# A change to a kernel

A Trainium2 kernel in raw Bass. Each change is traced through the code before it is run; then its result is given, and at the end why.

## The inputs

The reference program's inputs, by name, type and shape:

~~~text
L0_attn_x: float32 [4, 512, 128]
L0_attn_Wq: float32 [128, 128]
L0_attn_bq: float32 [128]
L0_attn_Wk: float32 [128, 128]
L0_attn_bk: float32 [128]
L0_attn_Wv: float32 [128, 128]
L0_attn_bv: float32 [128]
L0_attn_Wo: float32 [128, 128]
L0_attn_bo: float32 [128]
L0_ffn_W_r: float32 [128, 128]
L0_ffn_W_k: float32 [128, 128]
L0_ffn_W_v: float32 [128, 128]
L0_ffn_mu_r: float32 [128]
L0_ffn_mu_k: float32 [128]
L0_c: float32 [4, 128]
L0_wmod: float32 [128, 768]
~~~

## The kernel

This version passes the check below. Parts that the changes do not touch are left out, as marked.

~~~python
import struct
from contextlib import ExitStack
import concourse.bass as bass
from concourse import mybir
F32 = mybir.dt.float32
BF16 = mybir.dt.bfloat16
ACT = mybir.ActivationFunctionType
ALU = mybir.AluOpType
AX = mybir.AxisListType
P = 128
EPS = 1e-5
GATE_FLOOR = 0.25
MASKED = -1e30
ONES = struct.unpack("<f", struct.pack("<I", 0x3F803F80))[0]
def adaln_block(nc, x, Wq, bq, Wk, bk, Wv, bv, Wo, bo, W_r, W_k, W_v, mu_r, mu_k, c, wmod, out):
    B, S, E = x.shape
    D = 8
    NT = S // P
    BLK = 64
    NB = S // BLK
    REACH = P // BLK
    WIN = 2 * REACH + 1
    PAIRS = E // D // 2
    GP = 4
    NG = PAIRS // GP
    NGROUPS = B * NG
    STEPS = NGROUPS * NB
    PARTS = 3
    PRODUCTS = [(0, 0), (0, 1), (0, 2), (1, 0), (1, 1), (2, 0)]
    MAX_ROW = len(PRODUCTS)
    VW = 32
    RING = 4
    LAG = 1
    UNITS = GP * NB // 2
    WARM = 20, 7, 5, 42
    WARM_BETWEEN = 2
    WARM_ROWS = 3
    OPENING = UNITS - 1
    CAUGHT_UP = [[(UNITS - 1, UNITS), (UNITS + 1,)], [(UNITS + 2,), (UNITS + 3,)], [(UNITS + 6,), (UNITS + 7,)]]
    BETWEEN = UNITS + 4, UNITS + 5
    assert E == P and S % P == 0 and NG * GP == PAIRS and GP * VW == P
    STATS, DEVIATION, NORMAL, NORMAL_END, TURN, Q, K, V, Q_END, K_END = range(10)
    PREPARE_AT = {2: [9, 11, 12, 13, 14, 15, 16, 17, 17, 18], 3: [15, 16, 19, 20, 22, 23, 24, 25, 26, 27]}
    (COLUMNS, SPREAD, SIZE, FLOOR, SPREAD_END, SIZE_END, FLOOR_END, BIAS, TURN_WEIGHTS, GATED, FOLD, FOLD_END) = range(12)
    GATES_AT = [2, 3, 4, 5, 6, 7, 8, 9, 9, 15, 28, 29]
    OUT_TURN, OUT, STATS2, DEVIATION2, NORMAL2, NORMAL2_END, TURN2, MIX_GATE, MIX_KEY, GATE, KEY, SQUARE, VALUE, SUM = range(14)
    FINISH_AT = {0: [20, 21, 22, 23, 24, 24, 27, 28, 31, 30, 33, 33, 35, 36],
                 1: [36, 37, 38, 39, 40, 40, 43, 44, 47, 46, 49, 49, 52, 53],
                 2: [51, 53, 55, 55, 56, 56, 57, 58, 58, 60, 61, 61, 63, 64]}
    MOVES_AT = {1: [(1, Q, 1), (2, K, 1), (3, Q_END, 1), (4, K_END, 1)],
                2: [(15, Q, 0), (16, K, 0), (18, Q_END, 0), (19, K_END, 0), (20, Q, 1), (21, K, 1), (22, Q_END, 1), (23, K_END, 1)],
                3: [(24, Q, 0), (25, K, 0), (27, Q_END, 0), (28, K_END, 0), (29, Q, 1), (30, K, 1), (31, Q_END, 1), (32, K_END, 1)]}
    COPIES_AT = {2: 9, 3: 23}
    ROWS_FROM = 3 * P
    HALF = NT // 2
    FINISHES = [(0, 0, NT), (1, 0, NT), (2, 0, NT), (3, 0, HALF), (3, HALF, NT)]
    HURRIED = B - 2
    TAIL = [(3, OUT_TURN), (3, OUT), (4, OUT_TURN), (3, STATS2), (3, DEVIATION2), (4, OUT), (4, STATS2), (4, DEVIATION2),
            (3, NORMAL2), (3, TURN2), (4, NORMAL2), (3, GATE), (4, TURN2), (3, KEY), (3, SQUARE), (4, GATE), (4, KEY),
            (4, SQUARE), (3, VALUE), (3, SUM), (4, VALUE), (4, SUM)]
    WARM_END = {(4, OUT): 14, (3, TURN2): 4}
    TILES_TO = [NT, 2 * NT, 3 * NT, 3 * NT + HALF, 4 * NT]
    ctx = ExitStack()
    with ctx:
        def sb(name, shape, dt=F32):
            return ctx.enter_context(nc.sbuf_tensor(name, shape, dt))
        def sem(name):
            return ctx.enter_context(nc.semaphore(name))
        pe, dve, act, pool, sp = nc.tensor, nc.vector, nc.scalar, nc.gpsimd, nc.sync
        xt = sb("xt", [P, B * NT, E])
        w_in = sb("w_in", [P, 7, E])
# ... lines 72 to 125 left out
        ps = ctx.enter_context(nc.psum_tensor("ps", [P, 4, 2, 512], F32))
# ... lines 127 to 134 left out
        MIX, SMALL, COPIES = 4 * 16, 5 * 16, 4 * 16
        MOVES = len(PRODUCTS) * 16
        OUTS = len(FINISHES) * 16
        slot_full = [sem(f"slot_full{n}") for n in range(4)]
        PLACE = {}
# ... lines 140 to 161 left out
        def full(*key):
            slot, bank, count = PLACE[key]
            return slot_full[slot], count
        def bank_of(*key):
            slot, bank, count = PLACE[key]
            return ps[:, slot, bank, :]
        def slot_of(*key):
            return ps[:, PLACE[key][0], :, :]
        def window(i):
            lo, hi = max(i - REACH, 0), min(i + REACH + 1, NB)
            return lo, hi, BLK * (lo - i + REACH), BLK * (hi - i + REACH)
        def group(n):
            return divmod(n, NG)
        def max_units(s, half):
            if s < len(CAUGHT_UP):
                return list(CAUGHT_UP[s][half])
            return [u for u in (UNITS + 4 + 2 * (s - 1) + half,) if u < NGROUPS * UNITS]
        def split_at(s):
            return [(n, h) for n in range(1, NGROUPS) for h in range(2) if s == NB * (n - 1) + 3 + 4 * h]
        def turned_at(s, half):
            return [(n, h) for n, h in split_at(s - 1) if half == ((n, h) == (NGROUPS - 1, 1))]
        def opening_at(q):
            return {2: [TURN], 5: [V], 11: [Q], 12: [K]}.get(q, [])
        def preparing_at(s):
            return [(1, Q_END)] * (s == 0) + [(1, K_END)] * (s == 1) + [(b, stage) for b, steps in PREPARE_AT.items() for stage, at in enumerate(steps) if s == at]
        def moving_at(s):
            return [(b, stage, g) for b, moves in MOVES_AT.items() for at, stage, g in moves if s == at]
        def gating_at(s):
            return [stage for stage, at in enumerate(GATES_AT) if s == at]
        def finishing_at(s):
            return [(f, stage) for f, steps in FINISH_AT.items() for stage, at in enumerate(steps) if s == at]
        def normalised_at(s):
            found = [(n, 0, NT) for n in range(NGROUPS - 1) if s == NB * (n + 1) + 2]
            return found + [(NGROUPS - 1, 0, HALF)] * (s == STEPS - 1)
        def ended_at(s):
            n, i = divmod(s, NB)
            if n == NGROUPS - 1 and i == NB // 2 - 1 + REACH:
                return [(n, 0, HALF)]
            return [(n, HALF if n == NGROUPS - 1 else 0, NT)] * (i == NB - 1)
        FULL_HIGH = slice(1, WIN, WIN - 2), slice(0, 3, 2)
        LOW_HIGH = slice(0, WIN, WIN - 1), slice(1, 3)
        LOW_FULL = slice(0, WIN - 1, WIN - 2), slice(1, 4, 2)
        LOW, HIGH = (slice(0, 1), slice(1, 2)), (slice(WIN - 1, WIN), slice(2, 3))
        def edges(i):
            return HIGH if i < REACH else LOW if i >= NB - REACH else LOW_HIGH
        def words(t):
            return t.rearrange("p a s -> p (a s)").bitcast(F32)
        def first_norm(b):
            if b == 1:
                return mean_var1[:, :, :], rstd1[:, :], xn1[:, :, :]
            return mean_var[:, 0, :, :], rstd[:, 0, :], xn[:, 0, :, :]
        def pe_program():
            held, filled_to, units, spare = {}, [0] * 4, [1], [0]
# ... lines 215 to 222 left out
            def unit(*key):
                slot = units[0] % 3
                units[0] += 1
                return ps[:, slot, :, :], place(key, slot, (0, 1))
            def bank(*key, at=(3, 0), roomy=False):
                slot, n = divmod(spare[0] % 6, 2) if roomy else at
                spare[0] += roomy
                return ps[:, slot, n, :], place(key, slot, (n,))
            def keep_warm(times, to):
                for t in range(times):
                    pe.transpose(to[:, 0:P], identF[:, :], identF[:, :])
            def turn_first(b, at=(3, 0)):
                pe.wait_ge(xn_set, NT * (b + 1))
                to, filled = bank("xnT", b, at=at)
                for t in range(NT):
                    e = pe.transpose(to[:, t * P:(t + 1) * P], first_norm(b)[2][:, t, :], identF[:, :])
                e.then_inc(filled)
            def project(b, k, at=(3, 0)):
                if k == 0:
                    pe.wait_ge(hT_set, b + 1)
# ... lines 243 to 245 left out
                pe.matmul(to, wqk[:, k, :], hT[:, b % 2, :], start=True, stop=True).then_inc(filled)
            def project_v(b, at=(3, 0)):
                if b == 0:
                    pe.wait_ge(v_w_in, 16)
# ... lines 250 to 256 left out
            def prepare(b, stage):
                if stage == TURN:
                    turn_first(b)
                elif stage in (Q, K):
                    project(b, stage - Q, at=(3, 1) if (b, stage) == (1, K) else (3, 0))
                elif stage == V:
                    project_v(b)
# ... lines 264 to 269 left out
            def max_scores(q):
                n, u = divmod(q, UNITS)
                b, g = group(n)
                i2, pp = divmod(u, GP)
                if q == 0:
                    pe.wait_ge(band_set, 6)
                    pe.wait_ge(identB_set, 1)
                if u == 0:
                    pe.wait_ge(q_in[b][g], MOVES)
                    pe.wait_ge(k_in[b][g], MOVES)
                    if b:
                        pe.wait_ge(copied_in[b], COPIES)
                to, filled = unit("max", q)
                if 2 < q < OPENING and not opening_at(q):
                    keep_warm(WARM_BETWEEN, to[:, 0, 3 * P:4 * P])
                for j in range(2):
                    i = 2 * i2 + j
                    for m in range(2):
                        masked_in_place(to, m, j, FULL_HIGH if i == 0 else LOW_FULL if i == NB - 1 else edges(i))
                for j in range(2):
                    i = 2 * i2 + j
                    lo, hi, c0, c1 = window(i)
                    for m in range(2):
                        half_rows = slice(BLK * m, BLK * (m + 1))
                        e = pe.matmul(to[BLK * j:BLK * (j + 1), m, c0:c1],
                                      q_ops[b][half_rows, GP * g + pp, BLK * i:BLK * (i + 1)],
                                      k_ops[b][half_rows, GP * g + pp, BLK * lo:BLK * hi], start=False, stop=True,
                                      skip_group_check=True)
                e.then_inc(filled)
            def turn_maxima(n, h, to):
                pe.wait_ge(parts_set, 2 * n + h + 1)
                return pe.transpose(to[0:2 * PARTS * GP * NB // 4, 0:P // 2].bitcast(BF16),
                                    max_parts[:, h, :, :, :, :].rearrange("p i m c a -> p (i m c a)"), identB[:, :])
            def exp_scores(s, half):
                n, i = divmod(s, NB)
                b, g = group(n)
                lo, hi, c0, c1 = window(i)
                for blk in range(NB // 2):
                    if half == 0 and i == max(2 * blk - REACH, 0):
                        pe.wait_ge(max_in[n][blk], 16)
                to, filled = unit("exp", s, half)
                for j in range(2):
                    for m in range(2):
                        masked_in_place(to, m, j, edges(i))
                for j in range(2):
                    for m in range(2):
                        half_rows = slice(BLK * m, BLK * (m + 1))
                        e = pe.matmul(to[BLK * j:BLK * (j + 1), m, c0:c1],
                                      k_ops[b][half_rows, GP * g + 2 * half + j, BLK * i:BLK * (i + 1)],
                                      q_ops[b][half_rows, GP * g + 2 * half + j, BLK * lo:BLK * hi], start=False, stop=True,
                                      skip_group_check=True)
                for n, h in turned_at(s, half):
                    e = turn_maxima(n, h, to[:, 0, ROWS_FROM:])
                    PLACE["rows", n, h] = PLACE["exp", s, half]
                e.then_inc(filled)
            def weighted_sums(s):
                n, i = divmod(s, NB)
                b, g = group(n)
                lo, hi, c0, c1 = window(i)
                pe.wait_ge(probs_set, 2 * (s + 1))
                if i == 0:
                    if g == 0:
                        pe.wait_ge(v1_set, b + 1)
                        if b == 0:
                            pe.wait_ge(hi_set, 6)
                    if n:
                        pe.wait_ge(sums_out, n)
                if n == NGROUPS - 1 and i == NB // 2 + REACH:
                    pe.wait_ge(sums_out, NGROUPS)
                for pp in range(GP):
                    e = pe.matmul(ps_sum[VW * pp:VW * (pp + 1), BLK * lo:BLK * hi], vals[b][:, i, GP * g + pp, :],
                                  probs[:, s % RING, pp, c0:c1], start=(i == 0), stop=(i == NB - 1),
                                  skip_group_check=True)
                e.then_inc(pv_done)
            def normalise(n, t0, t1):
                pe.wait_ge(sums_out, n + 1 + (t0 > 0))
                to, filled = bank("sums", n, t0, roomy=t0 > 0)
                for t in range(t0, t1):
                    e = pe.transpose(to[:, t * P:(t + 1) * P], sums_T[:, n % 2, t * P:(t + 1) * P], identF[:, :])
                e.then_inc(filled)
            def gate(stage):
                if stage == COLUMNS:
                    pe.wait_ge(wmod_rest_in, 16)
                    to, filled = bank("mod2")
                    for k, j in enumerate((3, 4)):
                        e = pe.matmul(to[:, k * B:(k + 1) * B], wmod_sb[:, j * E:(j + 1) * E], siluT[:, :], start=True, stop=True)
                    e.then_inc(filled)
                elif stage in (SPREAD, SPREAD_END):
                    k = (stage - SPREAD) // (SPREAD_END - SPREAD)
                    to, filled = bank("gates", k)
                    for t in range(2):
                        b = 2 * k + t
                        e = pe.matmul(to[:, t * 2 * E:(t + 1) * 2 * E], siluT[:, b:b + 1].to_broadcast([P, P]),
                                      wmod_sb[:, :].rearrange("p (k e) -> p k e", k=6)[:, 2::3, :], start=True, stop=True)
                    e.then_inc(filled)
                elif stage == TURN_WEIGHTS:
                    pe.wait_ge(mix_in, MIX)
                    to, filled = bank("mixes")
                    for k in range(3):
                        e = pe.transpose(to[:, k * E:(k + 1) * E], w_in[:, 4 + k, :], identF[:, :])
                    e.then_inc(filled)
            def finish(f, stage):
                b, t0, t1 = FINISHES[f]
                if stage == OUT_TURN:
                    pe.wait_ge(o_set, NG * b + NG + (t0 > 0))
                    to, filled = bank("o", f, roomy=b == B - 1)
                    for t in range(t0, t1):
                        e = pe.transpose(to[:, t * P:(t + 1) * P], o_tok[:, t, :], identF[:, :])
                    e.then_inc(filled)
                elif stage == OUT:
                    pe.wait_ge(oT_set, f + 1)
                    if f == 0:
                        pe.wait_ge(gated_set, 2)
                    to, filled = bank("wo", f, roomy=b == B - 1)
                    for t in range(t0, t1):
                        e = pe.matmul(to[:, t * P:(t + 1) * P], o_T[:, t * P:(t + 1) * P], wo_gated[:, b, :],
                                      start=True, stop=True)
                    e.then_inc(filled)
                elif stage == TURN2:
                    pe.wait_ge(xn2_set, TILES_TO[f])
                    to, filled = bank("xn2T", f, roomy=b == B - 1)
                    for t in range(t0, t1):
                        e = pe.transpose(to[:, t * P:(t + 1) * P], xn[:, 1, t, :], identF[:, :])
                    e.then_inc(filled)
                elif stage == GATE:
                    pe.wait_ge(h2_set, f + 1)
                    if f == 0:
                        pe.wait_ge(wT_set, 3)
                    if b < B - 1:
                        pe.wait_ge(mixed_set, 2 * f + 1)
                    else:
                        pe.wait_ge(wT_set, 7)
                    to, filled = bank("r", f, roomy=b == B - 1)
                    for t in range(t0, t1):
                        if b < B - 1:
                            e = pe.matmul(to[:, t * P:(t + 1) * P], mixed[:, 0, t * P:(t + 1) * P], wT[:, 5, :],
                                          start=True, stop=True)
                        for before in range(2 if b == B - 1 else 0):
                            e = pe.matmul(to[:, t * P:(t + 1) * P], h2[:, 1 - before + t * P:1 - before + (t + 1) * P],
                                          wT[:, before, :], start=before == 0, stop=before == 1, skip_group_check=True)
                    e.then_inc(filled)
                elif stage == KEY:
                    if b < B - 1:
                        pe.wait_ge(mixed_set, 2 * f + 2)
                    to, filled = bank("k2", f, roomy=b == B - 1)
                    if b < B - 1:
                        e = pe.matmul(to, wT[:, 6, :], mixed[:, 1, :], start=True, stop=True)
                    for before in range(2 if b == B - 1 else 0):
                        e = pe.matmul(to[:, P * t0:P * t1], wT[:, 2 + before, :], h2[:, 1 - before + P * t0:1 - before + P * t1],
                                      start=before == 0, stop=before == 1)
                    e.then_inc(filled)
                elif stage == VALUE:
                    pe.wait_ge(sq_set, f + 1)
                    to, filled = bank("v2", f, roomy=b == B - 1)
                    for t in range(t0, t1):
                        e = pe.matmul(to[:, t * P:(t + 1) * P], k_sq[:, t * P:(t + 1) * P], wv_gated[:, b, :],
                                      start=True, stop=True)
                    e.then_inc(filled)
# ... lines 428 to 450 left out
            def first_rows(h):
                to, filled = bank("rows", 0, h)
                turn_maxima(0, h, to[:, ROWS_FROM:]).then_inc(filled)
# ... lines 454 to 459 left out
            for s in range(STEPS + LAG):
                if s == REACH:
                    for q in BETWEEN:
                        max_scores(q)
                    pe.wait_ge(rows_out, 2)
                    keep_warm(WARM_ROWS, ps[:, 3, 0, :])
                if s < STEPS:
                    exp_scores(s, 0)
                if s == 1:
                    first_rows(1)
                for q in max_units(s, 0):
                    max_scores(q)
                if s < STEPS:
                    exp_scores(s, 1)
                for b, stage in preparing_at(s):
                    prepare(b, stage)
                for stage in gating_at(s):
                    gate(stage)
                for f, stage in finishing_at(s):
                    finish(f, stage)
                for n, t0, t1 in normalised_at(s):
                    normalise(n, t0, t1)
                for q in max_units(s, 1):
                    max_scores(q)
                if s >= LAG:
                    weighted_sums(s - LAG)
            finish(*TAIL[0])
            normalise(NGROUPS - 1, HALF, NT)
            for f, stage in TAIL[1:]:
                finish(f, stage)
                keep_warm(WARM_END.get((f, stage), 0), ps_sum)
        def act_program():
            def modulated(b):
                if b == 0:
                    act.wait_ge(modT_set, 2)
                elif b >= 2:
                    act.wait_ge(*full("v", b - 2))
                act.wait_ge(*full("xnT", b))
                act.activation(hT[:, b % 2, :], bank_of("xnT", b), ACT.Identity, bias=modT[:, 0, b:b + 1],
                               scale=modT[:, 1, b:b + 1]).then_inc(hT_set)
            def split_first(b, k):
                if k == 0 and b == 0:
                    act.wait_ge(cols_set, 2)
                if k == 0 and b:
                    act.wait_ge(rest_set, 2 * b)
                if k == 0 and b == 1:
                    act.wait_ge(lo_set, 2)
                if k == 0 and b >= 2:
                    for g in range(NG):
                        act.wait_ge(q_in[b - 2][g], MOVES)
# ... lines 510 to 515 left out
            def split_second(b, k):
                act.wait_ge(rest_set, 2 * b + k + 1)
                act.copy(qk_parts_of[b % 2][:, k, 1, :], qk_rest[:, k, :]).then_inc(mid_set)
# ... lines 519 to 526 left out
            def prepare(b, stage):
                if stage == TURN:
                    modulated(b)
                elif stage in (Q, K):
                    split_first(b, stage - Q)
                elif stage == V:
                    values(b)
                elif stage in (Q_END, K_END):
                    split_second(b, stage - Q_END)
            def move_maxima(n, h):
                if n:
                    for blk in (2 * h, 2 * h + 1):
                        act.wait_ge(max_in[n - 1][blk], 16)
                act.wait_ge(*full("rows", n, h))
                act.copy(max_rows[:, h, :], bank_of("rows", n, h)[0:2 * PARTS * GP * NB // 4, ROWS_FROM:ROWS_FROM + P // 2].bitcast(BF16)).then_inc(rows_out)
            def exp_scores(s, half):
                lo, hi, c0, c1 = window(s % NB)
                if s >= RING and half == 0:
                    act.wait_ge(pv_done, s - RING + 1)
                act.wait_ge(*full("exp", s, half))
                act.activation(probs[:, s % RING, half::2, c0:c1], slot_of("exp", s, half)[:, :, c0:c1], ACT.Exp).then_inc(probs_set)
            def sums(n, t0, t1, s):
                if n >= 2:
                    act.wait_ge(*full("sums", n - 2, 0))
                act.wait_ge(pv_done, s + 1)
                act.copy(sums_T[:, n % 2, P * t0:P * t1], ps_sum[:, P * t0:P * t1]).then_inc(sums_out)
            def gate(stage):
                if stage == TURN_WEIGHTS:
                    act.wait_ge(cols_set, 5)
                    act.wait_ge(*full("mixes"))
                    act.copy(wT[:, 4, :], bank_of("mixes")[:, 2 * E:3 * E]).then_inc(wT_set)
                    for k in range(2):
                        act.copy(wT[:, 5 + k, :], bank_of("mixes")[:, k * E:(k + 1) * E]).then_inc(wT_set)
                elif stage in (FOLD, FOLD_END):
                    k = (stage - FOLD) // (FOLD_END - FOLD)
                    act.wait_ge(wT_set, 3)
                    for before in range(2):
                        act.activation(wT[:, 2 * k + before, :], wT[:, 5 + k, :], ACT.Identity,
                                       scale=cols[:, 3 + k + 2 * before:4 + k + 2 * before]).then_inc(wT_set)
            def finish(f, stage):
                b, t0, t1 = FINISHES[f]
                ts, columns = slice(t0, t1), slice(P * t0, P * t1)
                before = min(f - 1, 2)
                if stage == OUT_TURN:
                    if f:
                        act.wait_ge(*full("wo", before))
                    act.wait_ge(*full("o", f))
                    act.activation(o_T[:, columns], bank_of("o", f)[:, columns], ACT.Identity, bias=cols[:, 2:3],
                                   scale=2.0).then_inc(oT_set)
                elif stage == TURN2:
                    if f == 0:
                        act.wait_ge(h2_zero, 1)
                        act.wait_ge(mod2_set, 2)
                    else:
                        act.wait_ge(mixed_set, 2 * min(f, B - 1))
                    act.wait_ge(*full("xn2T", f))
                    act.activation(h2[:, 1 + P * t0:1 + P * t1], bank_of("xn2T", f)[:, columns], ACT.Identity,
                                   bias=modT[:, 2, b:b + 1], scale=modT[:, 3, b:b + 1]).then_inc(h2_set)
                elif stage == GATE:
                    if f:
                        act.wait_ge(y_set, before + 1)
                    act.wait_ge(*full("r", f))
                    act.activation(gate_r[:, ts, :].rearrange("p t e -> p (t e)"), bank_of("r", f)[:, columns], ACT.Tanh,
                                   scale=0.5).then_inc(r_set)
                elif stage == KEY:
                    if f:
                        act.wait_ge(x2_set, before + 1)
                    act.wait_ge(*full("k2", f))
                    act.activation(k_relu[:, columns], bank_of("k2", f)[:, columns], ACT.Relu).then_inc(relu_set)
                elif stage == SQUARE:
                    if f:
                        act.wait_ge(*full("v2", before))
                    act.wait_ge(relu_set, f + 1)
                    act.square(k_sq[:, columns], k_relu[:, columns]).then_inc(sq_set)
# ... lines 601 to 611 left out
            split_first(0, 0)
            split_first(0, 1)
            split_second(0, 0)
            split_second(0, 1)
            values(0)
            act.copy(vals[1][:, :, :, :].rearrange("p i h w -> p (i h w)"),
                     zero_col.to_broadcast([P, NB * PAIRS * VW])).then_inc(vals1_cleared)
            for q in range(OPENING):
                for stage in opening_at(q):
                    prepare(1, stage)
                if q == UNITS // 2:
                    move_maxima(0, 0)
                    place_maxima(act, 0, 0)
            for s in range(STEPS + LAG + 1):
                if s < STEPS:
                    exp_scores(s, 0)
                if s == 1:
                    move_maxima(0, 1)
                    place_maxima(act, 0, 1)
                for n, h in turned_at(s, 0):
                    move_maxima(n, h)
                for n, t0, t1 in ended_at(s - LAG - 1) if s > LAG else []:
                    if t1 == NT:
                        sums(n, t0, t1, s - LAG - 1)
                if s < STEPS:
                    exp_scores(s, 1)
                for n, h in turned_at(s, 1):
                    move_maxima(n, h)
                for b, stage in preparing_at(s):
                    prepare(b, stage)
                for stage in gating_at(s):
                    gate(stage)
                for f, stage in finishing_at(s):
                    finish(f, stage)
            for f, stage in TAIL:
                finish(f, stage)
        def dve_program():
            steps = [0]
            def step(instruction):
                instruction.then_inc(dve_steps)
                steps[0] += 1
            def deviation(source, at, u, mv, made):
                for t, tile in zip(at, source):
                    step(dve.bn_stats(stats[:, u, t, :], xt[:, tile, :]))
                dve.wait_ge(dve_steps, steps[0])
                for t in at:
                    dve.bn_aggr(mv[:, t, :], stats[:, u, t, :]).then_inc(made)
            def first_deviation(b, t0, t1):
# ... lines 660 to 665 left out
                deviation(range(NT * b + t0, NT * b + t1), range(t0, t1), 0, mv, var_set)
            def normal(tiles, at, mv, rs, to, made):
                for t, tile in zip(at, tiles):
                    dve.tensor_scalar(to[:, t, :], xt[:, tile, :], mv[:, t, 0:1], rs[:, t:t + 1],
                                      ALU.subtract, ALU.mult).then_inc(made)
            def first_normal(b):
                dve.wait_ge(rstd_set, b + 1)
                mv, rs, to = first_norm(b)
                normal(range(NT * b, NT * (b + 1)), range(NT), mv, rs, to, xn_set)
            def rest_of(k):
                dve.wait_ge(hi_set, k + 1)
                dve.scalar_tensor_tensor(qk_rest[:, k, :], bank_of("qk", 0, k), cols[:, k:k + 1],
                                         qk_parts_of[0][:, k, 0, :], ALU.add, ALU.subtract).then_inc(rest_set)
            def low_of(k):
                dve.wait_ge(mid_set, k + 1)
                dve.tensor_tensor(qk_parts_of[0][:, k, 2, :], qk_rest[:, k, :], qk_parts_of[0][:, k, 1, :],
                                  ALU.subtract).then_inc(lo_set)
            def values(b):
                dve.wait_ge(v0_set, b + 1)
                dve.tensor_copy(vals[b][BLK:P, :, :, 16:16 + D],
                                bank_of("v", b)[BLK:P, :].rearrange("p (i h d) -> p i h d", i=NB, d=D)).then_inc(v1_set)
            def prepare(b, stage):
                if stage in (STATS, DEVIATION):
                    first_deviation(b, HALF * (stage - STATS), HALF * (stage - STATS + 1))
# ... lines 690 to 701 left out
            def sums(n, t0, t1, s):
                dve.wait_ge(*full("sums", n - 2, 0))
                dve.wait_ge(pv_done, s + 1)
                dve.tensor_copy(sums_T[:, n % 2, P * t0:P * t1], ps_sum[:, P * t0:P * t1]).then_inc(sums_out)
            def normalise(n, t0, t1):
                b, g = group(n)
                ts, nt = slice(t0, t1), t1 - t0
                if n and g == 0:
                    dve.wait_ge(*full("o", b - 1))
                dve.wait_ge(*full("sums", n, t0))
                turned = bank_of("sums", n, t0)[:, P * t0:P * t1].rearrange("p (t h w) -> p t h w", t=nt, w=16)
                step(dve.reciprocal(inv[:, n % 2, ts, :], turned[:, :, :, D]))
                dve.wait_ge(dve_steps, steps[0])
                dst = o_tok[:, ts, :].rearrange("p t (g h d) -> p t g h d", g=NG, d=D)[:, :, g, :, :]
                dve.tensor_tensor(dst, turned[:, :, :, 0:D],
                                  inv[:, n % 2, ts, :].unsqueeze(3).to_broadcast([P, nt, 2 * GP, D]), ALU.mult).then_inc(o_set)
            def gate(stage):
                if stage == COLUMNS:
                    dve.wait_ge(*full("mod2"))
                    made = bank_of("mod2")[:, 0:2 * B].rearrange("p (k b) -> p k b", k=2)
                    dve.tensor_copy(modT[:, 2:3, :], made[:, 0:1, :]).then_inc(mod2_set)
                    dve.tensor_scalar(modT[:, 3:4, :], made[:, 1:2, :], 1.0, None, ALU.add).then_inc(mod2_set)
                elif stage in (SPREAD, SPREAD_END):
                    k = (stage - SPREAD) // (SPREAD_END - SPREAD)
                    dve.wait_ge(*full("gates", k))
                    dve.tensor_scalar(g_sign[:, k, :], bank_of("gates", k), 0.0, 0.5, ALU.is_ge, ALU.subtract).then_inc(g_set)
                elif stage in (SIZE, SIZE_END):
                    k = (stage - SIZE) // (SIZE_END - SIZE)
                    dve.wait_ge(g_set, 2 * k + 1)
                    dve.scalar_tensor_tensor(g_size[:, k, :], g_sign[:, k, :], 2.0, bank_of("gates", k), ALU.mult, ALU.mult).then_inc(g_set)
                elif stage in (FLOOR, FLOOR_END):
                    k = (stage - FLOOR) // (FLOOR_END - FLOOR)
                    dve.wait_ge(g_set, 2 * k + 2)
                    dve.scalar_tensor_tensor(g_size[:, k, :], g_size[:, k, :], GATE_FLOOR, g_sign[:, k, :], ALU.max, ALU.mult).then_inc(gates_set)
            def finish(f, stage):
                b, t0, t1 = FINISHES[f]
                ts, columns = slice(t0, t1), slice(P * t0, P * t1)
                hurried, before = b >= HURRIED, min(f - 1, 2)
                xb = xt[:, NT * b + t0:NT * b + t1, :]
                if stage == OUT:
                    dve.wait_ge(biased, b + 1)
                    dve.wait_ge(*full("wo", f))
                    dve.tensor_tensor(xb, bank_of("wo", f)[:, columns].rearrange("p (t e) -> p t e", e=E), xb,
                                      ALU.add).then_inc(x1_set)
                elif stage == STATS2:
                    if f:
                        dve.wait_ge(rstd2_set, before + 1)
                        dve.wait_ge(xn2_set, TILES_TO[before])
                    dve.wait_ge(x1_set, f + 1)
                    end = t1 if hurried else HALF
                    deviation(range(NT * b + t0, NT * b + end), range(t0, end), 1, mean_var[:, 1, :, :], var2_set)
                elif stage == DEVIATION2 and not hurried:
                    deviation(range(NT * b + HALF, NT * b + t1), range(HALF, t1), 1, mean_var[:, 1, :, :], var2_set)
                elif stage == NORMAL2 and hurried:
                    dve.wait_ge(*full("xn2T", before))
                    dve.wait_ge(rstd2_set, f + 1)
                    normal(range(NT * b + t0, NT * b + t1), range(t0, t1), mean_var[:, 1, :, :], rstd[:, 1, :], xn[:, 1, :, :], xn2_set)
                elif stage == MIX_GATE and b == HURRIED:
                    dve.wait_ge(*full("v2", f - 1))
                    dve.wait_ge(h2_set, f + 1)
                    dve.tensor_tensor(h2_diff[:, :], h2[:, 0:S], h2[:, 1:1 + S], ALU.subtract).then_inc(diff_set)
                    dve.wait_ge(*full("k2", f - 1))
                    dve.wait_ge(diff_set, f + 1)
                    for k in range(2):
                        dve.scalar_tensor_tensor(mixed[:, k, :], h2_diff[:, :], cols[:, 5 + k:6 + k], h2[:, 1:1 + S],
                                                 ALU.mult, ALU.add).then_inc(mixed_set)
                elif stage == VALUE:
                    if f:
                        dve.wait_ge(x2_set, before + 1)
                    dve.wait_ge(*full("v2", f))
                    dve.scalar_tensor_tensor(y2[:, ts, :].rearrange("p t e -> p (t e)"),
                                             gate_r[:, ts, :].rearrange("p t e -> p (t e)"), 1.0, bank_of("v2", f)[:, columns],
                                             ALU.add, ALU.mult).then_inc(y_set)
                elif stage == SUM and hurried:
                    dve.wait_ge(y_set, f + 1)
                    dve.tensor_tensor(xb, xb, y2[:, ts, :], ALU.add).then_inc(x2_set)
# ... lines 778 to 835 left out
        def pool_program():
            steps = [0]
            def step(instruction):
                instruction.then_inc(pool_steps)
                steps[0] += 1
            def inverse_deviation(to, variance, made):
                step(pool.tensor_scalar(to, variance, EPS, None, ALU.add))
                pool.wait_ge(pool_steps, steps[0])
                pool.tensor_tensor(to, to, minus_half[:, 0:to.shape[1]], ALU.pow).then_inc(made)
            def normal(u, b, t0, t1, made):
                for t in range(t0, t1):
                    pool.tensor_scalar(xn[:, u, t, :], xt[:, NT * b + t, :], mean_var[:, u, t, 0:1], rstd[:, u, t:t + 1],
                                       ALU.subtract, ALU.mult).then_inc(made)
            def rest_of(b, k):
                pool.wait_ge(hi_set, 4 * b + 2 * k)
                pool.tensor_tensor(qk_rest[:, k, :], qk32[:, k, :], qk_parts_of[b % 2][:, k, 0, :],
                                   ALU.subtract).then_inc(rest_set)
            def low_of(b, k):
                pool.wait_ge(mid_set, 2 * b + k + 1)
                pool.tensor_tensor(qk_parts_of[b % 2][:, k, 2, :], qk_rest[:, k, :], qk_parts_of[b % 2][:, k, 1, :],
                                   ALU.subtract).then_inc(lo_set)
            def first_inverse(b):
                pool.wait_ge(var_set, NT * (b + 1))
                mv, rs, to = first_norm(b)
                inverse_deviation(rs, mv[:, :, 1], rstd_set)
            def prepare(b, stage):
                if stage == DEVIATION:
                    first_inverse(b)
                elif stage == NORMAL:
                    pool.wait_ge(rstd_set, b + 1)
                    pool.wait_ge(*full("xnT", 0 if b == 2 else b - 1))
                    normal(0, b, 0, HALF, xn_set)
                elif stage == NORMAL_END:
                    normal(0, b, HALF, NT, xn_set)
                elif stage in (Q, K):
                    rest_of(b, stage - Q)
                elif stage in (Q_END, K_END):
                    low_of(b, stage - Q_END)
            def split_maxima(n, h):
                nm, rest = neg_max[:, n % 2, h, :, :, :], max_rest[:, h, :, :, :]
                parts = [max_parts[:, h, :, :, part, :] for part in range(PARTS)]
                if n:
                    pool.wait_ge(*full("rows", n - 1, h))
                pool.wait_ge(neg_max_set, UNITS * n + UNITS // 2 * (h + 1))
                step(pool.tensor_copy(parts[0], nm))
                pool.wait_ge(pool_steps, steps[0])
                step(pool.tensor_tensor(rest, nm, parts[0], ALU.subtract))
                pool.wait_ge(pool_steps, steps[0])
                step(pool.tensor_copy(parts[1], rest))
                pool.wait_ge(pool_steps, steps[0])
                pool.tensor_tensor(parts[2], rest, parts[1], ALU.subtract).then_inc(parts_set)
            def clear_vals(b):
                if b == 1:
                    pool.wait_ge(vals1_cleared, 1)
                else:
                    pool.memset(vals[b][:, :, :, :], 0.0).then_inc(vals_cleared)
                    pool.wait_ge(vals_cleared, b + 1 - (b > 0))
                for m in range(2):
                    if m:
                        pool.wait_ge(vals_set, 2 * b + 1)
                    pool.memset(vals[b][BLK * m:BLK * (m + 1), :, :, 16 * m + D:16 * m + D + 1], 1.0).then_inc(vals_set)
                pool.wait_ge(vals_set, 2 * b + 2)
            def gate(stage):
                if stage == BIAS:
                    pool.wait_ge(bo_in, 16)
                    pool.wait_ge(gates_set, 2)
                    pool.tensor_scalar(bo_rows[:, :], bo_rows[:, :], 2.0, None, ALU.mult).then_inc(gates_set)
                    pool.wait_ge(gates_set, 3)
                    pool.tensor_tensor(bo_gated[:, :, :], gates[:, :, 0, :], bo_rows[:, :].unsqueeze(1).to_broadcast([P, B, E]),
                                       ALU.mult).then_inc(bo_set)
                elif stage == GATED:
                    pool.wait_ge(wT_set, 1)
                    pool.wait_ge(mix_in, MIX)
                    pool.tensor_tensor(wo_gated[:, :, :], gates[:, :, 0, :], w_in[:, 3, :].unsqueeze(1).to_broadcast([P, B, E]),
                                       ALU.mult).then_inc(gated_set)
                    pool.tensor_tensor(wv_gated[:, :, :], gates[:, :, 1, :], wT[:, 4, :].unsqueeze(1).to_broadcast([P, B, E]),
                                       ALU.mult).then_inc(gated_set)
            def add_bias(b):
                xb = xt[:, NT * b:NT * (b + 1), :]
                pool.wait_ge(xn_set, NT * (b + 1))
                pool.wait_ge(bo_set, 1)
                pool.tensor_tensor(xb, xb, bo_gated[:, b, :].unsqueeze(1).to_broadcast([P, NT, E]), ALU.add).then_inc(biased)
# ... lines 918 to 929 left out
            def finish(f, stage):
                b, t0, t1 = FINISHES[f]
                hurried, before = b >= HURRIED, min(f - 1, 2)
                xb = xt[:, NT * b:NT * (b + 1), :]
                if stage == OUT_TURN and b < B - 1:
                    add_bias(b)
                elif stage == DEVIATION2:
                    if f:
                        pool.wait_ge(xn2_set, TILES_TO[before])
                    pool.wait_ge(var2_set, TILES_TO[f])
                    inverse_deviation(rstd[:, 1, t0:t1], mean_var[:, 1, t0:t1, 1], rstd2_set)
                elif stage == NORMAL2 and not hurried:
                    pool.wait_ge(rstd2_set, f + 1)
                    if f:
                        pool.wait_ge(*full("xn2T", f - 1))
                    normal(1, b, 0, HALF, xn2_set)
                elif stage == NORMAL2_END and not hurried:
                    normal(1, b, HALF, NT, xn2_set)
                elif stage == MIX_GATE and not hurried:
                    if f:
                        pool.wait_ge(*full("v2", f - 1))
                    pool.wait_ge(h2_set, f + 1)
                    pool.tensor_tensor(h2_diff[:, :], h2[:, 0:S], h2[:, 1:1 + S], ALU.subtract).then_inc(diff_set)
                    mix(f, 0)
                elif stage == MIX_KEY and not hurried:
                    mix(f, 1)
                elif stage == SUM and not hurried:
                    pool.wait_ge(y_set, f + 1)
                    pool.tensor_tensor(xb, xb, y2[:, :, :], ALU.add).then_inc(x2_set)
# ... lines 959 to 974 left out
                pool.affine_select(out=band[half_rows, 1, :], in_=band[half_rows, 1, :], compare_op=ALU.is_ge, fill=MASKED,
                                   base=0, pattern=[[1, BLK]], channel_multiplier=-1).then_inc(band_set)
                pool.affine_select(out=band[half_rows, 2, :], in_=band[half_rows, 2, :], compare_op=ALU.is_ge, fill=MASKED,
                                   base=0, pattern=[[-1, BLK]], channel_multiplier=1).then_inc(band_set)
            pool.wait_ge(band_set, 6)
            first_inverse(1)
            keys(pool, 0, 0, 0, hi_set, 2)
            keys(pool, 0, 0, 1, mid_set, 2)
            keys(pool, 0, 0, 2, lo_set, 2)
            for b in range(1, B):
                clear_vals(b)
            for q in range(OPENING):
                if opening_at(q) == [K]:
                    split_maxima(0, 1)
                for stage in opening_at(q):
                    prepare(1, stage)
                if q == UNITS // 2:
                    split_maxima(0, 0)
            for s in range(STEPS + LAG):
                for n, h in split_at(s):
                    split_maxima(n, h)
                for f, stage in finishing_at(s):
                    finish(f, stage)
                for stage in gating_at(s):
                    gate(stage)
                for b, stage in preparing_at(s):
                    prepare(b, stage)
                if s == STEPS - NB:
                    add_bias(B - 1)
            for f, stage in TAIL:
                finish(f, stage)
        def place_maxima(queue, n, h):
            b, g = group(n)
            count, blocks = 2 * PARTS * GP, NB // 4
            first = BLK - PARTS * D + MAX_ROW
            queue.wait_ge(rows_out, 2 * n + h + 1)
            for i in range(blocks):
                at = P * (blocks * h + i)
                queue.dma_start(q_ops[b][first:first + D * (2 * PARTS - 1) + 1:D, GP * g:GP * (g + 1), at:at + P],
                                max_rows[count * i:count * (i + 1), h, :]).then_inc(max_in[n][blocks * h + i], 16)
        def moved(queue, to, b, g, r, k, part, arrived):
            queue.dma_start(to[r:P:D, GP * g:GP * (g + 1), :],
                            qk_parts_of[b % 2][BLK * g:BLK * (g + 1), k, part, :]).then_inc(arrived, 16)
        def queries(queue, b, g, part, ready, count):
            if part == 0 and b == 0:
                queue.wait_ge(q0_cleared, 1)
            queue.wait_ge(ready, count)
            for r, product in enumerate(PRODUCTS):
                if product[0] == part:
                    moved(queue, q_ops[b], b, g, r, 0, part, q_in[b][g])
# ... lines 1025 to 1031 left out
        def sp_program():
            def load_x(b):
                sp.dma_start(xt[:, NT * b:NT * (b + 1), :], x[b].rearrange("(t p) e -> p t e", p=P)).then_inc(x_in[b], 16)
            def move(b, stage, g):
                if stage == Q:
# ... lines 1037 to 1045 left out
            def copy_constants(b):
                for ops in (q_ops, k_ops):
                    for r in range(MAX_ROW, D):
                        sp.dma_start(ops[b][r:P:D, :, :], ops[0][D - 1:P:D, :, :]).then_inc(copied_in[b], 16)
            def store(f):
                b, t0, t1 = FINISHES[f]
                sp.wait_ge(x2_set, f + 1)
                sp.dma_start(out[b].rearrange("(t p) e -> p t e", p=P)[:, t0:t1, :],
                             xt[:, NT * b + t0:NT * b + t1, :]).then_inc(out_done, 16)
            load_x(0)
            sp.dma_start(wmod_sb[:, 0:2 * E], wmod[:, 0:2 * E]).then_inc(wmod_in, 16)
            for n, w in enumerate((Wq, Wk)):
                sp.dma_start(w_in[:, n, :], w).then_inc(qk_w_in, 16)
            for n, v in enumerate((bq, bk, bv, mu_r, mu_k)):
                sp.dma_start(rows[n:n + 1, :], v.rearrange("(a d) -> a d", a=1)).then_inc(small_in, 16)
            load_x(1)
            sp.dma_start(w_in[:, 2, :], Wv).then_inc(v_w_in, 16)
            for g in range(1):
                for part, ready in enumerate((hi_set, mid_set, lo_set)):
                    queries(sp, 0, g, part, ready, 1)
            for part, ready in enumerate((hi_set, mid_set, lo_set)):
                queries(sp, 0, 1, part, ready, 1)
                keys(sp, 0, 1, part, ready, 2)
            sp.dma_start(wmod_sb[:, 2 * E:6 * E], wmod[:, 2 * E:6 * E]).then_inc(wmod_rest_in, 16)
            sp.dma_start(bo_rows[:, :], bo.rearrange("(a d) -> a d", a=1).to_broadcast([P, E])).then_inc(bo_in, 16)
            for n, w in enumerate((Wo, W_r, W_k, W_v)):
                sp.dma_start(w_in[:, 3 + n, :], w).then_inc(mix_in, 16)
            copy_constants(1)
            for b in range(2, B):
                load_x(b)
            for stage in (Q, K, Q_END, K_END):
                move(1, stage, 0)
            for s in range(STEPS + LAG):
                for n, h in split_at(s - 1):
                    place_maxima(sp, n, h)
                for b, stage, g in moving_at(s):
                    move(b, stage, g)
                for b, at in COPIES_AT.items():
                    if s == at:
                        copy_constants(b)
                for f, stage in finishing_at(s):
                    if stage == SUM:
                        store(f)
            for f in range(B - 1, len(FINISHES)):
                store(f)
            sp.wait_ge(out_done, OUTS)
        pe_program()
        act_program()
# ... lines 1094 to 1096 left out
_INS = ['L0_attn_x', 'L0_attn_Wq', 'L0_attn_bq', 'L0_attn_Wk', 'L0_attn_bk', 'L0_attn_Wv', 'L0_attn_bv',
        'L0_attn_Wo', 'L0_attn_bo', 'L0_ffn_W_r', 'L0_ffn_W_k', 'L0_ffn_W_v', 'L0_ffn_mu_r', 'L0_ffn_mu_k',
        'L0_c', 'L0_wmod']
def kernel(**inputs):
# ... lines 1101 to 1106 left out
    for name in _INS:
        a = _np.ascontiguousarray(inputs[name])
        arrays[f"in_{name}_dram"] = a
        args.append(nc.dram_tensor(f"in_{name}_dram", a.shape, _mybir.dt.from_np(a.dtype), kind="ExternalInput").ap())
    shape = inputs['L0_attn_x'].shape
    args.append(nc.dram_tensor("out_0_dram", shape, _mybir.dt.float32, kind="ExternalOutput").ap())
# ... lines 1113 to 1116 left out
~~~

## The check

Each version is built for the chip and then run in the instruction-level simulator with its race detector on. The run must end, and the outputs must be finite and agree with the reference within bounds. A version can fail by a data race, a semaphore race, a deadlock, NaN or inf, wrong values, a read of memory that it has not written, or a refusal by the build. The simulator fills memory that was never written with NaN and refuses most reads of bytes that still belong to an earlier tile. The race detector takes semaphore waits and drains, with what follows from them, as order. Queue order serves between TensorE's matmuls and transposes, except in the row-tile case below; on another engine it does not order a compute instruction's write after an earlier compute instruction's read, whatever the distance. It also counts as data races, when nothing orders them, two engines on one PSUM bank and 32-partition quadrant, reads included; two matmuls from different row tiles of one tiling mode into one bank and quadrant; and two Pool instructions in which different Q7 cores both read or both write the same 16 partitions, the cores being counted from each operand's start partition. A wait on an engine's compute instruction covers its earlier compute instructions. Most reads of SBUF or PSUM bytes last written under another tensor's name are refused, padding included.

## Change 1, to the kernel above

~~~diff
--- before.py
+++ after.py
@@ -34,7 +34,7 @@
     UNITS = GP * NB // 2
     WARM = 20, 7, 5, 42
     WARM_BETWEEN = 2
-    WARM_ROWS = 3
+    WARM_ROWS = 6
     OPENING = UNITS - 1
     CAUGHT_UP = [[(UNITS - 1, UNITS), (UNITS + 1,)], [(UNITS + 2,), (UNITS + 3,)], [(UNITS + 6,), (UNITS + 7,)]]
     BETWEEN = UNITS + 4, UNITS + 5
@@ -46,11 +46,11 @@
     OUT_TURN, OUT, STATS2, DEVIATION2, NORMAL2, NORMAL2_END, TURN2, MIX_GATE, MIX_KEY, GATE, KEY, SQUARE, VALUE, SUM = range(14)
     FINISH_AT = {0: [20, 21, 22, 23, 24, 24, 27, 28, 31, 30, 33, 33, 35, 36],
                  1: [36, 37, 38, 39, 40, 40, 43, 44, 47, 46, 49, 49, 52, 53],
-                 2: [51, 53, 55, 55, 56, 56, 57, 58, 58, 60, 61, 61, 63, 64]}
+                 2: [51, 53, 55, 55, 56, 56, 58, 59, 59, 61, 62, 62, 63, 64]}
     MOVES_AT = {1: [(1, Q, 1), (2, K, 1), (3, Q_END, 1), (4, K_END, 1)],
                 2: [(15, Q, 0), (16, K, 0), (18, Q_END, 0), (19, K_END, 0), (20, Q, 1), (21, K, 1), (22, Q_END, 1), (23, K_END, 1)],
                 3: [(24, Q, 0), (25, K, 0), (27, Q_END, 0), (28, K_END, 0), (29, Q, 1), (30, K, 1), (31, Q_END, 1), (32, K_END, 1)]}
-    COPIES_AT = {2: 9, 3: 23}
+    COPIES_AT = {2: 6, 3: 10}
     ROWS_FROM = 3 * P
     HALF = NT // 2
     FINISHES = [(0, 0, NT), (1, 0, NT), (2, 0, NT), (3, 0, HALF), (3, HALF, NT)]
@@ -181,15 +181,19 @@
         def turned_at(s, half):
             return [(n, h) for n, h in split_at(s - 1) if half == ((n, h) == (NGROUPS - 1, 1))]
         def opening_at(q):
-            return {2: [TURN], 5: [V], 11: [Q], 12: [K]}.get(q, [])
+            return {2: [TURN], 5: [V], 12: [Q]}.get(q, [])
         def preparing_at(s):
-            return [(1, Q_END)] * (s == 0) + [(1, K_END)] * (s == 1) + [(b, stage) for b, steps in PREPARE_AT.items() for stage, at in enumerate(steps) if s == at]
+            return [(1, stage) for at, stage in enumerate((K, Q_END, K_END)) if s == at] + [(b, stage) for b, steps in PREPARE_AT.items() for stage, at in enumerate(steps) if s == at]
         def moving_at(s):
             return [(b, stage, g) for b, moves in MOVES_AT.items() for at, stage, g in moves if s == at]
         def gating_at(s):
             return [stage for stage, at in enumerate(GATES_AT) if s == at]
         def finishing_at(s):
             return [(f, stage) for f, steps in FINISH_AT.items() for stage, at in enumerate(steps) if s == at]
+        def passing_at(s):
+            return bool({stage for b, stage in preparing_at(s)} & {TURN, Q, K, V} or normalised_at(s)
+                        or set(gating_at(s)) & {COLUMNS, SPREAD, SPREAD_END, TURN_WEIGHTS}
+                        or {stage for f, stage in finishing_at(s)} & {OUT_TURN, OUT, TURN2, GATE, KEY, VALUE})
         def normalised_at(s):
             found = [(n, 0, NT) for n in range(NGROUPS - 1) if s == NB * (n + 1) + 2]
             return found + [(NGROUPS - 1, 0, HALF)] * (s == STEPS - 1)
@@ -280,7 +284,7 @@
                     if b:
                         pe.wait_ge(copied_in[b], COPIES)
                 to, filled = unit("max", q)
-                if 2 < q < OPENING and not opening_at(q):
+                if 2 < q < UNITS + 6 and not opening_at(q):
                     keep_warm(WARM_BETWEEN, to[:, 0, 3 * P:4 * P])
                 for j in range(2):
                     i = 2 * i2 + j
@@ -322,10 +326,13 @@
                     e = turn_maxima(n, h, to[:, 0, ROWS_FROM:])
                     PLACE["rows", n, h] = PLACE["exp", s, half]
                 e.then_inc(filled)
-            def weighted_sums(s):
+            def weighted_sums(s, piece=0, pieces=1):
                 n, i = divmod(s, NB)
                 b, g = group(n)
                 lo, hi, c0, c1 = window(i)
+                middle = (lo + hi + 1) // 2
+                lo, hi = (lo if piece == 0 else middle), (hi if piece == pieces - 1 else middle)
+                c0, c1 = BLK * (lo - i + REACH), BLK * (hi - i + REACH)
                 pe.wait_ge(probs_set, 2 * (s + 1))
                 if i == 0:
                     if g == 0:
@@ -340,7 +347,8 @@
                     e = pe.matmul(ps_sum[VW * pp:VW * (pp + 1), BLK * lo:BLK * hi], vals[b][:, i, GP * g + pp, :],
                                   probs[:, s % RING, pp, c0:c1], start=(i == 0), stop=(i == NB - 1),
                                   skip_group_check=True)
-                e.then_inc(pv_done)
+                if piece == pieces - 1:
+                    e.then_inc(pv_done)
             def normalise(n, t0, t1):
                 pe.wait_ge(sums_out, n + 1 + (t0 > 0))
                 to, filled = bank("sums", n, t0, roomy=t0 > 0)
@@ -479,10 +487,13 @@
                     finish(f, stage)
                 for n, t0, t1 in normalised_at(s):
                     normalise(n, t0, t1)
+                pieces = 2 if max_units(s, 1) and (s - LAG) % NB and s >= LAG and not passing_at(s) else 1
+                if pieces == 2:
+                    weighted_sums(s - LAG, 0, pieces)
                 for q in max_units(s, 1):
                     max_scores(q)
                 if s >= LAG:
-                    weighted_sums(s - LAG)
+                    weighted_sums(s - LAG, pieces - 1, pieces)
             finish(*TAIL[0])
             normalise(NGROUPS - 1, HALF, NT)
             for f, stage in TAIL[1:]:
@@ -621,7 +632,6 @@
                     prepare(1, stage)
                 if q == UNITS // 2:
                     move_maxima(0, 0)
-                    place_maxima(act, 0, 0)
             for s in range(STEPS + LAG + 1):
                 if s < STEPS:
                     exp_scores(s, 0)
@@ -984,13 +994,13 @@
             for b in range(1, B):
                 clear_vals(b)
             for q in range(OPENING):
-                if opening_at(q) == [K]:
-                    split_maxima(0, 1)
                 for stage in opening_at(q):
                     prepare(1, stage)
                 if q == UNITS // 2:
                     split_maxima(0, 0)
             for s in range(STEPS + LAG):
+                if s == 0:
+                    split_maxima(0, 1)
                 for n, h in split_at(s):
                     split_maxima(n, h)
                 for f, stage in finishing_at(s):
@@ -999,7 +1009,7 @@
                     gate(stage)
                 for b, stage in preparing_at(s):
                     prepare(b, stage)
-                if s == STEPS - NB:
+                if s == STEPS - 2 * NB + 2:
                     add_bias(B - 1)
             for f, stage in TAIL:
                 finish(f, stage)
@@ -1070,6 +1080,7 @@
             sp.dma_start(bo_rows[:, :], bo.rearrange("(a d) -> a d", a=1).to_broadcast([P, E])).then_inc(bo_in, 16)
             for n, w in enumerate((Wo, W_r, W_k, W_v)):
                 sp.dma_start(w_in[:, 3 + n, :], w).then_inc(mix_in, 16)
+            place_maxima(sp, 0, 0)
             copy_constants(1)
             for b in range(2, B):
                 load_x(b)
~~~

### Trace

1. The hunks in order:
- `WARM_ROWS` 3 to 6: three more transposes into slot 3, bank 0.
- `FINISH_AT[2]`: TURN2 to SQUARE one step later each. OUT_TURN stays at 51 and OUT at 53.
- `COPIES_AT`: constants of q_ops/k_ops[2] and [3] are copied at steps 6 and 10.
- `opening_at`/`preparing_at`: Q of batch 1 at q = 12; K, Q_END, K_END at s = 0, 1, 2.
- `passing_at`: a new predicate, no memory.
- `keep_warm` in `max_scores` now up to q = 21: columns 384 to 511 of the unit's bank 0.
- `weighted_sums` takes `piece, pieces`: ps_sum, probs, pv_done.
- PE loop: piece 0 goes before the second max units.
- `place_maxima(…, 0, 0)` moves from the ACT queue to SP: q_ops[0], max_in[0][0..1].
- Pool: `split_maxima(0, 1)` goes to s = 0.
- Pool: `add_bias(B - 1)` goes from `STEPS - NB` to `STEPS - 2 * NB + 2`: xt, `biased`.

2. Sizes. `FINISHES` names batches 0 to 3, so B = 4. E = 128 gives PAIRS = 8, NG = 2, NGROUPS = 8. `NT * P` columns fill one 512-word bank, so NT = 4, NB = 8, UNITS = 16, STEPS = 64, REACH = 2. The schedule ending at 64 agrees with `range(STEPS + LAG)`.

3. `WARM_ROWS`: `pe.wait_ge(rows_out, 2)` stands before these transposes, so ACT has read the rows out of bank (3, 0). Six transposes add no new access.

4. Copies. Could an earlier copy overwrite live data? Copies write q_ops[2], k_ops[2] rows 6 and 7 of every 8, from ops[0] row 7. Batch 2's buffers sharing memory with batch 0 would already have destroyed group 1's maxima (steps 8 to 15) at step 9, and batch 3's sharing with batch 1 would have destroyed batch 1's maxima at step 23, so these are likely separate buffers. The sources are the rows `copy_constants(1)` already reads. The readers wait `copied_in[b]`. This holds.

5. Batch 1's K. Does bank (3, 1) still get read before reuse? PE projects K at s = 0 into (3, 1); ACT runs `split_first(1, 1)` at s = 0 after both exps. PE's first `weighted_sums(0)` at s = 1 waits `hi_set` 6, while `rest_of(1, 1)` waits 4 + 2 = 6, so that value includes K's split. Pool's order was Q, `split_maxima(0, 1)`, K, and is the same now. ACT at s = 1 needs rest_set 3 (Pool, q = 12), and at s = 2 rest_set 4 (Pool, s = 0). Pool's `split_maxima(0, 1)` needs neg_max_set 16, from unit 15, which PE issues at s = 0 before K. No cycle appears. The bodies of `project` and `split_first` are partly left out.

6. `keep_warm` for q = 15 to 21. These units run at s = 0, 1 and before s = 2. Could columns 384 and up hold rows not yet copied? Rows share an exp slot only from `turned_at(4, …)`, since the first split is at s = 3. Rows of group 0 use slot 3. The transposes follow `unit(...)` and precede `masked_in_place`, as for q = 3 to 14. The slot wait itself is in left-out lines.

7. `weighted_sums` split. At s = 2, i = 1: lo 0, hi 4, middle 2; columns 0–127 then 128–255, with c0 = 64 and 192. At i = 4: lo 2, hi 7, middle 5. At i = 7: lo 5, hi 8, middle 7. No piece is empty, and the pieces tile the window. `(s - LAG) % NB` excludes i = 0, so a `start=True` matmul is never split; a second one would have cleared the bank's bits, by the Trainium skill's PSUM page. Max units end at s = 54, before the last group, so its `sums_out` waits are not split. Piece 0 waits probs_set, and only the last piece increments pv_done, whose count stays one per step. This closes.

8. `place_maxima(sp, 0, 0)`. It waits `rows_out` 1, which comes from ACT's move at q = 8 via PE and Pool's `split_maxima(0, 0)`. Does that chain need anything SP issues later? Batch 1's x, Wv, batch 0's q moves and its k moves of group 1 are earlier on SP, and its k moves of group 0 are earlier on Pool; what follows is copies, x[2], x[3] and batch 1's moves. Batch 1's operands are first needed at q = 32, s = 7. No deadlock. The rows written are 46, 54, …, 86, all 6 mod 8, while `copy_constants(1)` reads rows 7 mod 8.

9. `add_bias(3)` now runs at s = 64 − 16 + 2 = 50. Its own data: it waits `xn_set` 16, so the normals of batch 3, which read xt tiles 12 to 15, are done, and `bo_set` 1. So the tiles themselves are safe to change.

10. What about the counter? Each `add_bias` ends in `.then_inc(biased)`, and DVE waits by position: `dve.wait_ge(biased, b + 1)`. Pool calls `add_bias(b)` for b < 3 in `finish(f, OUT_TURN)`: steps 20, 36 and 51. Before the change the order was 0, 1, 2 (at 51), 3 (at 56). Now it is 0 at 20, 1 at 36, 3 at 50, 2 at 51. Hence `biased` = 3 means batches 0, 1 and 3.

11. DVE at s = 53 runs `finish(2, OUT)`: it waits `biased` 3, then `full("wo", 2)`, then reads and writes `xt[:, 8:12, :]`. Pool's `add_bias(2)`, the fourth increment, reads and writes those same bytes. Does another wait order them? `wo` 2 is PE, after `oT_set` from ACT, after `o`, after `o_set` from DVE: no Pool instruction after `add_bias(2)` is there. At s = 51 Pool runs `split_maxima(7, 0)` before finish, so parts_set for it does not cover the bias; `split_maxima(7, 1)` is at 55. Pool's `SUM` of f = 1 at 53 raises x2_set, which DVE awaits only at `VALUE` for f = 2, step 63. bank (3, 0)'s earlier occupants for f = 1 are read by ACT and DVE. Nothing printed between orders the pair.

12. So Pool's tensor_tensor on xt tiles 8 to 11 and DVE's on the same tiles are unordered read-modify-writes. Even when Pool runs ahead in time, the wait met by the third increment covers only Pool's work through `add_bias(3)`. The increments themselves come from one engine in order, so this is no semaphore race; nor does anything hang, since counts still reach 3 and 4.

13. Moving finish(2) TURN2 to SQUARE by one step keeps every engine's order: TURN2 58, MIX 59, KEY 61, GATE 62, SQUARE 62, VALUE 63, read by the stage list as MIX_GATE 59, MIX_KEY 59, GATE 61, KEY 62, SQUARE 62. All still precede VALUE at 63.

14. Weighing: the splits, the copies and the SP move close. The reordered `biased` count leaves DVE's residual add of batch 2 unordered with Pool's bias add on every schedule. The forecast is a data race on xt; wrong values would come only if the timing actually crossed.

Verdict before the run: it fails with a data race (chance of passing: 4 in 100).

### Result

The version failed with a data race.

~~~text
RaceCondition: Single-core race (core 0)
READ(xt) without proper synchronization with prior op WRITE(xt) which is Pool instruction #153, but this READ is only synchronized with Pool instructions through #152.
Prior Instruction I-4761 :  PL TensorTensor wait:S[bo_set]>=1 out=[dt.float32@xt_set+1024:[[2048, 128], [1, 512]]] in=[dt.float32@xt_set+1024:[[2048, 128], [1, 512]], dt.float32@bo_gated_set+256:[[512, 128], [0, 4], [1, 128]]] op=AluOpType.add  update:S[biased]++1
Current Instruction I-4351 : DVE TensorTensor wait:S[slot_full3]>=39 out=[dt.float32@xt_set+1024:[[2048, 128], [1, 512]]] in=[dt.float32@ps_set+3072:[[4096, 128], [1, 512]], dt.float32@xt_set+1024:[[2048, 128], [1, 512]]] op=AluOpType.add  update:S[x1_set]++1
~~~

## Trying a fix

Steps 9 to 11 found it: Pool #153, the write at xt+1024, is `add_bias(2)`; DVE's residual add is covered only through #152, `add_bias(3)`. The fault is `if s == STEPS - 2 * NB + 2:`. Restoring batch order repairs it; step 51 does, since `finish` precedes that line.

~~~diff
--- before.py
+++ after.py
@@ -1010,5 +1010,5 @@
                 for b, stage in preparing_at(s):
                     prepare(b, stage)
-                if s == STEPS - 2 * NB + 2:
+                if s == STEPS - 2 * NB + 3:
                     add_bias(B - 1)
             for f, stage in TAIL:
~~~

At s = 51 Pool runs `finish(2, OUT_TURN)` before `add_bias(3)`, so the third `biased` increment covers batch 2 and the fourth batch 3, still five steps earlier than in the original. `add_bias(3)` keeps its waits on `xn_set` and `bo_set`, so no new wait can hang. The remaining risk is a fault hidden by the first, in the later TURN2, now in the same step as `normalise(6, …)`, or in left-out bank waits. A pass is likely. Chance of passing: 88 in 100.

The patched version passed the check.

The pass confirms that batch order in Pool's queue removes the race. It cures the fault, adding no wait, and gives up one step of the earlier bias. In the try, "#152, `add_bias(3)`" is false: the four instructions of `split_maxima(7, 0)` follow that call, so #152 is likely the last of them. The wait for `full("wo", 2)` covers it, since PE awaits `parts_set` 15 at s = 52, before it computes `wo` 2 at s = 53; the third `biased` increment alone covers only up to `add_bias(3)`. The other hunks passed only together, none proven alone, and the patched version was not run on a chip.

## Why change 1 failed

`biased` is a plain count, and `dve.wait_ge(biased, b + 1)` assumes that the increments come in the order 0, 1, 2, 3. The rule comes from the code's counting and the message: a count raised by an engine's compute instructions covers its compute instructions up to the one that raised it, whichever batch the waiter means. The first kernel was protected by its bias for batch 3 at step 56, after step 51.

On a chip the Trainium skill's architecture page calls engines independent unless a semaphore orders them, so two read-modify-writes of one tile could lose an update; a wrong result was not run.

The trace in hindsight. The deciding steps 10 and 11 hold.

Step 7 is false in "At s = 2, i = 1: lo 0, hi 4, middle 2": `passing_at(2)` is true through COLUMNS and `passing_at(3)` through SPREAD, so the first split is at s = 4, i = 3, with lo 1, hi 6, middle 4.

Step 13 is false in "KEY 61, GATE 62"; its own list gives GATE 61, KEY 62. Its "keeps every engine's order" is true only among the stages of finish(2): on PE and ACT, for one, TURN2 now follows the exp scores of step 58, which it used to precede.

Step 4's separate buffers are an inference from earlier timing, and steps 5 and 6 lean on left-out lines. The patched version keeps every other hunk of change 1, which settles those doubts for the check.

To carry over. When a call that increments a shared counter is moved, list all increments in their new queue order and check that each `wait_ge` count still covers the item its waiter reads, or that another wait orders it.
